# A change to a kernel

A Trainium2 kernel in raw Bass. Each change is traced through the code before it is run; then its result is given, and at the end why.

## The inputs

The reference program's inputs, by name, type and shape:

~~~text
x: float32 [12500, 64]
src: int32 [212500]
dst: int32 [212500]
edge_attr_16: float32 [212500, 16]
L0_gnn_enc_W: float32 [64, 64]
L0_gnn_enc_b: float32 [64]
L0_gnn_msg_W1: float32 [3, 144, 64]
L0_gnn_msg_b1: float32 [3, 64]
L0_gnn_msg_W2: float32 [3, 64, 64]
L0_gnn_msg_b2: float32 [3, 64]
L0_gnn_gru_Wih: float32 [3, 64, 192]
L0_gnn_gru_Whh: float32 [3, 64, 192]
L0_gnn_gru_bih: float32 [3, 192]
L0_gnn_gru_bhh: float32 [3, 192]
L0_gnn_ro_W1: float32 [64, 64]
L0_gnn_ro_b1: float32 [64]
L0_gnn_ro_W2: float32 [64, 64]
L0_gnn_ro_b2: float32 [64]
~~~

## The kernel

This version passes the check below. Parts that the changes do not touch are left out, as marked.

~~~python
import concourse.bass as bass
from concourse import mybir
from contextlib import ExitStack
F32 = mybir.dt.float32
BF16 = mybir.dt.bfloat16
I32 = mybir.dt.int32
U32 = mybir.dt.uint32
ALU = mybir.AluOpType
ACT = mybir.ActivationFunctionType
AX = mybir.AxisListType
LAYERS = 3
HID = 64
EDGE_DIM = 16
NODES = 12500
EDGES = 212500
EDGE_TILES = 8
STEP = EDGE_TILES * 128
STEPS = -(-EDGES // STEP)
WINDOW = 96
FEATS = WINDOW + EDGE_DIM
# ... lines 21 to 40 stand in the diff
def build(nc, io):
    with ExitStack() as ctx:
        def sb(name, shape, dt=F32):
            return ctx.enter_context(nc.sbuf_tensor(name, shape, dt))
        def sem(name):
            return ctx.enter_context(nc.semaphore(name))
        p_tab = [nc.dram_tensor(f"p_tab{l}", [NPAD, HID], F32).ap() for l in range(LAYERS)]
        q_tab = [nc.dram_tensor(f"q_tab{l}", [NWIN, HID], F32).ap() for l in range(LAYERS)]
        range_tab = nc.dram_tensor("range_tab", [2, STEPS], F32).ap()
        ident = sb("ident", [128, 128], BF16)
        zeros = sb("zeros", [128, CHUNK])
        iota_i = sb("iota_i", [128, WINDOW], I32)
        stair_i = sb("stair_i", [1, STEPS], I32)
        stair = sb("stair", [1, STEPS])
# ... lines 55 to 61 stand in the diff
        gate_w = sb("gate_w", [128, LAYERS, 4 * HID])
        deg_w = sb("deg_w", [128, LAYERS, 4 * HID])
        bias_zr = sb("bias_zr", [128, LAYERS])
        bias_hzr = sb("bias_hzr", [128, LAYERS])
        bias_in = sb("bias_in", [HID, LAYERS])
        bias_hn = sb("bias_hn", [128, LAYERS])
        ro_w1 = sb("ro_w1", [128, HID])
        ro_b1 = sb("ro_b1", [HID, 1])
        ro_w2b = sb("ro_w2b", [HID + 1, HID])
        low_high = sb("low_high", [STEPS // 2, 2, 2])
        dst_i = sb("dst_i", [128, STEPS, EDGE_TILES], I32)
        base_all = sb("base_all", [128, STEPS])
        rel = sb("rel", [128, STEPS, EDGE_TILES])
        base_f = sb("base_f", [1, STEPS])
        high_f = sb("high_f", [1, STEPS])
# ... lines 77 to 86 left out
        state = sb("state", [128, NWIN])
        degree = sb("degree", [128, NWIN])
        dst_steps = degree[0:STEPS // 2, 0:2 * STEP].bitcast(I32).rearrange("p (j e) -> p j e", j=2)
        idx = [sb(f"idx{s}", [128, EDGE_TILES], U32) for s in range(GATHER_SLOTS)]
        p_src = [sb(f"p_src{s}", [128, EDGE_TILES, HID]) for s in range(GATHER_SLOTS)]
        hot_t = [sb(f"hot_t{s}", [128, EDGE_TILES, WINDOW], BF16) for s in range(2)]
        hot = [sb(f"hot{s}", [128, EDGE_TILES, WINDOW]) for s in range(2)]
        pick = [sb(f"pick{s}", [128, STEP]) for s in range(2)]
# ... lines 95 to 105 stand in the diff
        diff = sb("diff", [HID, CHUNK])
        zdiff = sb("zdiff", [128, CHUNK])
        h_next = sb("h_next", [128, CHUNK])
        stage = [sb(f"stage{s}", [CPART, 2, 4, HID]) for s in range(2)]
        hid = sb("hid", [HID + 1, CHUNK])
# ... lines 111 to 121 left out
        bank = [ctx.enter_context(nc.psum_tensor(f"bank{i}", [128, 512], F32)) for i in range(5)]
        iota_ps = bank[0][:, 0:WINDOW]
        sum_ps = bank[1]
        zr_ps, n_ps, pq_ps = bank[2], bank[3], bank[4]
        hott_ps = ctx.enter_context(nc.psum_tensor("hott_ps", [128, STEP], BF16))
        pre_ps = [ctx.enter_context(nc.psum_tensor(f"pre_ps{s}", [128, EDGE_TILES, HID], F32)) for s in range(2)]
        consts = sem("consts")
        dst_in = sem("dst_in")
        steps_in = sem("steps_in")
        weights_in = sem("weights_in")
        reduced = sem("reduced")
        range_out = sem("range_out")
        range_in = sem("range_in")
        setup = sem("setup")
# ... lines 136 to 145 stand in the diff
        enc_kept = sem("enc_kept")
        enc_projected = sem("enc_projected")
        enc_staged = sem("enc_staged")
        stored = [sem(f"stored{s}") for s in range(2)]
# ... lines 150 to 165 left out
        chunk_in = sem("chunk_in")
        gates_ps = sem("gates_ps")
        zr_ready = sem("zr_ready")
        gru = sem("gru")
# ... lines 170 to 172 left out
        staged = sem("staged")
        hid_ps = sem("hid_ps")
        hid_ready = sem("hid_ready")
# ... lines 176 to 179 left out
        out_done = sem("out_done")
        def done(k):
            return k + (CREDIT + 1)
# ... lines 183 to 185 left out
            return k + CREDIT
        def arrivals(k, s, each, slots=2):
            return (k - s) * (each // slots) + each
        def cols(c):
# ... lines 190 to 206 stand in the diff
            eng.wait_ge(windows, 1)
            return (eng.value_load(flags[0:1, 0:1], min_val=1, max_val=MAX_PASSES),
                    eng.value_load(flags[0:1, 1:2], min_val=0, max_val=STEPS + MAX_PASSES))
        def run_layer(eng, l, passes, slow, lead=None, front=None, back=None, trail=None, chunk_stage=None, end_pass=None,
                      end_passes=None):
            k0 = 0 if l == 0 else passes * (l * STEPS)
            last = k0 + passes * STEPS - 1
            def part(what, i, k, g, j):
# ... lines 215 to 221 stand in the diff
                    if j + 1 < LOOP_STEPS or not final:
                        part(front, i, k, g, j + 1)
# ... lines 224 to 231 stand in the diff
                part(front, 0, k, g, 0)
                round_of_steps(0, k, g, False, first=True)
                with eng.Fori(1, LOOPS - 1) as i:
                    round_of_steps(i, k, g, with_chunks)
                round_of_steps(LOOPS - 1, k, g, with_chunks, final=True)
                part(trail, LOOPS - 1, k, g, LOOP_STEPS - 1)
            with eng.If(slow == 0):
                one_pass(k0, l * STEPS, True)
            with eng.Else():
                with eng.Fori(0, passes) as w:
                    one_pass(k0 + w * STEPS, 0, False)
                    if end_pass:
                        end_pass(l, w, k0 + w * STEPS + (STEPS - 1))
                if end_passes:
                    end_passes(l)
# ... lines 247 to 256 stand in the diff
        enc_h_ps = [zr_ps, n_ps]
        enc_pq_ps = [pq_ps, sum_ps]
        def pq_view(ps):
            return ps[0:CPART, :].rearrange("p (j t f) -> p j t f", j=4, t=2)
        block = ctx.enter_context(nc.Block())
# ... lines 262 to 302 stand in the diff
            def lead(l, m, k, g, s):
                sp.wait_ge(added, slot_free(k, GATHER_SLOTS))
                settle(sp)
                sp.dma_start(idx[s][:], io["src"][bass.ds(m, 1)].rearrange("o p g -> (o p) g")).then_inc(idx_in[s], 16)
            def front(l, m, k, g, s):
                s = s % 2
                if isinstance(m, int) and m == 0:
                    all_stored(sp, l)
                sp.wait_ge(combined, slot_free(k))
                settle(sp)
                sp.dma_start(pick[s][WINDOW:FEATS, :], io["edge_t"][bass.ds(m, 1)].rearrange("o d e -> (o d) e")).then_inc(edge_in[s], 16)
                base = sp.value_load(base_i[0:1, bass.ds(m, 1)], min_val=0, max_val=NODES)
                sp.dma_start(source[0:WINDOW, l, s, :], q_tab[l][bass.ds(base, WINDOW), :]).then_inc(edge_in[s], 16)
            def end_pass(l, w, k):
                sp.sem_inc(pass_read, 1)
                sp.wait_ge(windows, (passes + 1) * l + w + 2)
                settle(sp)
# ... lines 320 to 326 stand in the diff
                    sp.dma_start(x_rows[:], chunk_rows(io["x_pad"], c)).then_inc(xr_in, 16)
            sp.wait_ge(zero_rows, 16 * LAYERS)
            for l in range(LAYERS):
                run_layer(sp, l, passes, slow, lead, front, None, None, chunk_stage, end_pass, end_passes)
        @block.gpsimd
# ... lines 332 to 346 stand in the diff
                pool.wait_ge(idx_in[s], arrivals(k, s, 16, GATHER_SLOTS))
                pool.wait_ge(added, slot_free(k, GATHER_SLOTS))
                settle(pool)
                for g in range(EDGE_TILES):
                    pool.indirect_dma_start(
                        out=p_src[s][:, g, :], out_offset=None, in_=p_tab[l],
                        in_offset=bass.IndirectOffsetOnAxis(ap=idx[s][:, g:g + 1], axis=0)).then_inc(gathered[s], 16)
            def end_pass(l, w, k):
                pool.wait_ge(added, done(k))
                settle(pool)
                pool.inc_swdge_sem(gathered, [16 * EDGE_TILES * STEPS // GATHER_SLOTS] * GATHER_SLOTS, mode="sub")
                pool.sem_inc(pass_read, 1)
# ... lines 359 to 362 left out
        def _(pe):
            pe.sem_inc(enc_ps, CREDIT)
            pe.sem_inc(enc_projected, CREDIT)
            pe.sem_inc(flipped, CREDIT)
            pe.sem_inc(combined, CREDIT)
# ... lines 368 to 378 stand in the diff
                hn = h_enc[s][:].rearrange("q (p j) -> q j p", j=4)
                for j in range(4):
                    last = nc.tensor.matmul(enc_pq_ps[s][0:CPART, j * 128:(j + 1) * 128], hn[HID:128, j, :],
# ... lines 382 to 395 stand in the diff
                if l:
                    pe.wait_ge(vw_sb, l)
                nc.tensor.matmul(zr_ps[0:HID + 1, 0:3 * HID], w2t_b2[:, l, :], wih[:, l, :], start=True, stop=True).then_inc(vw_ps, 1)
            pe.wait_ge(vw_sb, LAYERS)
            pe.wait_ge(cleared, 1)
            pe.wait_ge(consts, 2)
            pe.wait_ge(enc_staged, done(CHUNKS - 1))
            passes, slow = load_flags(pe)
            def lead(l, m, k, g, s):
                s = s % 2
                pe.wait_ge(hot_t_ready, done(k))
                pe.wait_ge(pick_ready, single_free(k))
                for g in range(EDGE_TILES):
                    last = nc.tensor.transpose(hott_ps[0:WINDOW, g * 128:(g + 1) * 128], hot_t[s][:, g, :], ident[:])
                last.then_inc(flipped, 1)
            def front(l, m, k, g, s):
                s = s % 2
                pe.wait_ge(pick_ready, done(k))
                pe.wait_ge(edge_in[s], arrivals(k, s, 32))
                pe.wait_ge(added, slot_free(k))
                for g in range(EDGE_TILES):
                    last = nc.tensor.matmul(pre_ps[s][:, g, :], pick[s][0:KEDGE, g * 128:(g + 1) * 128],
                                            source[0:KEDGE, l, s, :], start=True, stop=True)
                last.then_inc(combined, 1)
            def back(l, m, k, g, s):
                s = s % 2
                pe.wait_ge(hot_ready, done(k))
                pe.wait_ge(msg_ready, done(k))
                pe.wait_ge(summed, single_free(k))
                for g in range(EDGE_TILES):
# ... lines 426 to 441 stand in the diff
                    if l < LAYERS - 1:
                        pe.wait_ge(staged, n + 1)
                        hn = h_next[:].rearrange("q (p j) -> q j p", j=4)
                        for q in range(4):
                            end = nc.tensor.matmul(pq_ps[0:CPART, q * 128:(q + 1) * 128], hn[HID:128, q, :],
                                                   w1_nodes[HID:128, l + 1, :], start=True, stop=True)
# ... lines 448 to 454 stand in the diff
                    pe.wait_ge(norm, c * NORM_OPS + 1)
                    hv = hid[:].rearrange("q (p j) -> q j p", j=4)
                    for q in range(4):
                        end = nc.tensor.matmul(pq_ps[0:CPART, q * HID:(q + 1) * HID], hv[:, q, :], ro_w2b[:],
                                               start=True, stop=True)
                    end.then_inc(y_ps, 1)
            for l in range(LAYERS):
                if l == LAYERS - 1:
                    pe.wait_ge(staged, CHUNKS * l + 1)
                run_layer(pe, l, passes, slow, lead, front, back, None, chunk_stage)
        @block.scalar
        def _(act):
            for credit in (enc_kept, enc_staged):
                act.sem_inc(credit, CREDIT)
            def enc_chunk(c, s, n_stored):
                act.wait_ge(enc_h, done(c))
                nc.scalar.copy(state[HID:128, cols(c)], h_enc[s][HID:128, :]).then_inc(enc_kept, 1)
                act.wait_ge(enc_projected, done(c))
# ... lines 473 to 486 stand in the diff
                nc.scalar.copy(gate_w[0:HID, l, 0:3 * HID], zr_ps[0:HID, 0:3 * HID])
                nc.scalar.copy(deg_w[HID:HID + 1, l, 0:3 * HID], zr_ps[HID:HID + 1, 0:3 * HID]).then_inc(vw_sb, 1)
            passes, slow = load_flags(act)
            act.wait_ge(cleared, 1)
            act.wait_ge(bias_ready, 1)
            for credit in (pick_ready, msg_ready):
# ... lines 493 to 498 stand in the diff
                act.wait_ge(flipped, done(k))
                act.wait_ge(combined, slot_free(k))
                nc.scalar.copy(pick[s][0:WINDOW, :], hott_ps[0:WINDOW, :]).then_inc(pick_ready, 1)
            def back(l, m, k, g, s):
                s = s % 2
# ... lines 504 to 521 stand in the diff
                if j == 3 and l < LAYERS - 1:
                    act.wait_ge(gru, GRU_OPS * (n + 1) + 1)
# ... lines 524 to 538 stand in the diff
                if j == 7 and l == LAYERS - 1:
                    act.wait_ge(norm, (c + 1) * NORM_OPS + 1)
                    if isinstance(c, int) and c == CHUNKS - 1:
                        act.dma_start(io["out"][c * CHUNK:NODES, :].rearrange("(p j) f -> p j f", j=4),
                                      y_out[0:LAST_PART]).then_inc(out_done, 16)
                    else:
# ... lines 545 to 577 stand in the diff
                op.then_inc(setup, 1)
                dve.wait_ge(setup, chain[0])
            dve.wait_ge(consts, 2)
            nc.vector.tensor_copy(iota_ps, iota_i[:])
            nc.vector.tensor_copy(stair[:], stair_i[:])
# ... lines 583 to 589 stand in the diff
            link(nc.vector.tensor_tensor(spread[:], high_f[:], base_f[:], ALU.subtract))
            nc.vector.tensor_reduce(late_n[:], late[:], AX.X, ALU.add)
            link(nc.vector.tensor_reduce(widest[:], spread[:], AX.X, ALU.max))
            link(nc.vector.tensor_scalar(reach[:], rungs[:], widest[0:1, 0:1], None, ALU.is_le))
            link(nc.vector.tensor_reduce(passes_f[:], reach[:], AX.X, ALU.add))
# ... lines 595 to 606 stand in the diff
            node = iota_ps.unsqueeze(1).to_broadcast([128, EDGE_TILES, WINDOW])
            def lead(l, m, k, g, s):
                s = s % 2
# ... lines 610 to 615 left out
            def back(l, m, k, g, s):
                r, s = s, s % 2
                dve.wait_ge(gathered[r], arrivals(g, r, 16 * EDGE_TILES, GATHER_SLOTS))
                dve.wait_ge(combined, done(k))
                dve.wait_ge(msg_ready, slot_free(k))
                nc.vector.tensor_tensor(pre[s][:], pre_ps[s][:], p_src[r][:], ALU.add).then_inc(added, 1)
            def trail(l, m, k, g, s):
                base = dve.value_load(base_i[0:1, bass.ds(m, 1)], min_val=0, max_val=NODES)
                dve.wait_ge(scattered, done(k))
# ... lines 625 to 627 left out
                nc.vector.tensor_tensor(degree[HID:HID + 1, here], sum_ps[HID:HID + 1, 0:WINDOW],
                                        degree[HID:HID + 1, here], ALU.add).then_inc(summed, 1)
            def end_pass(l, w, k):
                dve.wait_ge(hot_ready, done(k))
                dve.wait_ge(pass_read, (passes * l + w + 1) * 2)
                nc.vector.tensor_scalar(rel[:], rel[:], float(-WINDOW), None, ALU.add)
                nc.vector.tensor_scalar(start_f[:], start_f[:], float(WINDOW), None, ALU.add).then_inc(window_step, 1)
# ... lines 635 to 637 left out
                settle(dve)
            def end_passes(l):
                nc.vector.tensor_tensor(rel[:], dst_i[:], base_all[:].unsqueeze(2).to_broadcast([128, STEPS, EDGE_TILES]), ALU.subtract)
                nc.vector.tensor_copy(start_f[:], base_f[:]).then_inc(window_step, 1)
# ... lines 642 to 648 stand in the diff
                    dve.wait_ge(chunk_in, n + 1)
                    dve.wait_ge(summed, done(last))
# ... lines 651 to 665 stand in the diff
                        dve.wait_ge(h_kept, n + 1)
                    else:
                        dve.wait_ge(hid_ps, c + 1)
                    nc.vector.tensor_tensor(h_next[HID:128, :], n_hi[HID:128, :], zdiff[HID:128, :], ALU.add).then_inc(gru, 1)
                if j == 5 and l == LAYERS - 1:
# ... lines 671 to 673 left out
                    nc.vector.tensor_tensor(y[:], pq_ps[0:CPART, 0:4 * HID].rearrange("p (j f) -> p j f", j=4), x_rows[:], ALU.add).then_inc(norm, 1)
                    dve.wait_ge(norm, n0 + 1)
                    nc.vector.tensor_reduce(ysum[:], y[:], AX.X, ALU.add).then_inc(norm, 1)
                    dve.wait_ge(norm, n0 + 2)
                    nc.vector.tensor_scalar(ymean[:], ysum[:], 1.0 / HID, None, ALU.mult).then_inc(norm, 1)
                    dve.wait_ge(norm, n0 + 3)
                    nc.vector.tensor_tensor(yc[:], y[:], ymean[:].unsqueeze(2).to_broadcast([CPART, 4, HID]), ALU.subtract).then_inc(norm, 1)
                    dve.wait_ge(norm, n0 + 4)
                    nc.vector.tensor_tensor(ysq[:], yc[:], yc[:], ALU.mult).then_inc(norm, 1)
                    dve.wait_ge(norm, n0 + 5)
                    nc.vector.tensor_reduce(vsum[:], ysq[:], AX.X, ALU.add).then_inc(norm, 1)
                    dve.wait_ge(norm, n0 + 6)
                    nc.vector.tensor_scalar(veps[:], vsum[:], 1.0 / HID, EPS, ALU.mult, ALU.add).then_inc(norm, 1)
                if j == 6 and l == LAYERS - 1:
                    n0 = c * NORM_OPS + 1
# ... lines 689 to 698 stand in the diff
                    dve.wait_ge(gru, GRU_OPS * CHUNKS * l + 1)
                run_layer(dve, l, passes, slow, lead, front, back, trail, chunk_stage, end_pass, end_passes)
def kernel(**inputs):
# ... lines 702 to 705 left out
    padded = STEPS * STEP
# ... lines 707 to 710 left out
    src = pad(a["src"], padded).reshape(STEPS, EDGE_TILES, 128)
    dst = pad(a["dst"], padded, NODES)
    edge = pad(a["edge_attr_16"], padded)
    x = pad(a["x"], NPAD)
    def gates(v):
# ... lines 716 to 722 stand in the diff
        "dst_steps": dst.reshape(STEPS // 2, 2, STEP),
        "edge_t": edge.reshape(STEPS, STEP, EDGE_DIM).transpose(0, 2, 1),
        "enc_W": a["enc_W"],
        "enc_b": a["enc_b"][:, None],
        "w1_nodes": np.concatenate([w1[:, :HID], w1[:, HID:2 * HID]], 2).transpose(1, 0, 2),
        "w1_edge": np.concatenate([w1[:, 2 * HID:], a["msg_b1"][:, None]], 1).transpose(1, 0, 2),
        "w2t_b2": np.concatenate([a["msg_W2"], a["msg_b2"][:, None]], 1).transpose(2, 0, 1),
        "wih": gates(a["gru_Wih"]).transpose(1, 0, 2),
# ... lines 731 to 738 left out
    io = {}
    for name, v in arrays.items():
# ... lines 741 to 744 left out
        io[name] = nc.dram_tensor(f"in_{name}", v.shape, dt, kind="ExternalInput").ap()
    io["out"] = nc.dram_tensor("out", (NODES, HID), F32, kind="ExternalOutput").ap()
# ... lines 747 to 749 left out
~~~

## The check

Each version is built for the chip and then run in the instruction-level simulator with its race detector on. The run must end, and the outputs must be finite and agree with the reference within bounds. A version can fail by a data race, a semaphore race, a deadlock, NaN or inf, wrong values, a read of memory that it has not written, or a refusal by the build. The simulator fills memory that was never written with NaN and refuses most reads of bytes that still belong to an earlier tile.

## Change 1, to the kernel above

~~~diff
--- before.py
+++ after.py
@@ -21,20 +21,20 @@
 KEDGE = FEATS + 1
 LOOP_STEPS = 8
 LOOPS = STEPS // LOOP_STEPS
-CHUNK = 448
+CHUNK = 468
 CPART = CHUNK // 4
 CHUNKS = -(-NODES // CHUNK)
-LOOPED = LOOPS - 1
+LOOPED = CHUNKS - 1
+HALF = LOOP_STEPS // 2
 NPAD = CHUNKS * CHUNK
 NWIN = NPAD + WINDOW
 MAX_PASSES = NODES // WINDOW + 1
 LAST_PART = (NODES - (CHUNKS - 1) * CHUNK) // 4
 GATHER_SLOTS = 4
 CREDIT = GATHER_SLOTS
-ENC_SLOT = CHUNKS // 2
-TAIL = [(0, 0), (1, 0), (0, 1), (0, 2), (0, 3), (2, 0), (1, 1), (0, 4), (1, 2), (0, 5), (1, 3), (0, 6),
-        (2, 1), (1, 4), (0, 7), (2, 2), (1, 5), (2, 3), (1, 6), (2, 4), (1, 7), (2, 5), (2, 6), (2, 7)]
-assert CHUNKS - LOOPED == 3
+PAIRS = CHUNKS // 2
+X_PIECES = [(0, 2), (2, 10), (10, CHUNKS)]
+assert CHUNKS == 2 * PAIRS + 1 and LOOPED == LOOPS
 GRU_OPS = 6
 NORM_OPS = 9
 EPS = 1e-5
@@ -55,7 +55,7 @@
         rungs_i = sb("rungs_i", [1, MAX_PASSES], I32)
         rungs = sb("rungs", [1, MAX_PASSES])
         enc_w = sb("enc_w", [HID, HID])
-        enc_b = sb("enc_b", [128, 1])
+        enc_b = sb("enc_b", [HID, 1])
         w1_nodes = sb("w1_nodes", [128, LAYERS, 2 * HID])
         w2t_b2 = sb("w2t_b2", [HID, LAYERS, HID + 1])
         wih = sb("wih", [HID, LAYERS, 3 * HID])
@@ -95,11 +95,10 @@
         source = sb("source", [128, LAYERS, 2, HID])
         pre = [sb(f"pre{s}", [128, EDGE_TILES, HID]) for s in range(2)]
         msg = [sb(f"msg{s}", [128, EDGE_TILES, HID + 1]) for s in range(2)]
-        x_t = [sb(f"x_t{s}", [HID, CHUNK]) for s in range(2)]
-        chunk = [sb(f"chunk{s}", [128, CHUNK]) for s in range(2)]
-        h_enc = chunk
-        chunk_deg = [sb(f"chunk_deg{s}", [128, CHUNK]) for s in range(2)]
-        zr = [sb(f"zr{s}", [128, CHUNK]) for s in range(2)]
+        h_enc = [sb(f"h_enc{s}", [128, CHUNK]) for s in range(2)]
+        chunk = sb("chunk", [128, CHUNK])
+        chunk_deg = sb("chunk_deg", [128, CHUNK])
+        zr = sb("zr", [128, CHUNK])
         rn = sb("rn", [HID, CHUNK])
         npre = sb("npre", [HID, CHUNK])
         n_hi = sb("n_hi", [128, CHUNK])
@@ -136,10 +135,11 @@
         vw_ps = sem("vw_ps")
         vw_sb = sem("vw_sb")
         zero_rows = sem("zero_rows")
+        zeroed = sem("zeroed")
         cleared = sem("cleared")
         sums_clear = sem("sums_clear")
         bias_ready = sem("bias_ready")
-        xt_in = [sem(f"xt_in{s}") for s in range(2)]
+        x_in = [sem(f"x_in{q}") for q in range(len(X_PIECES))]
         enc_in = sem("enc_in")
         enc_ps = sem("enc_ps")
         enc_h = sem("enc_h")
@@ -190,17 +190,11 @@
             return bass.ds(c * CHUNK, CHUNK)
         def before(l, c):
             return c + l * CHUNKS
-        gate_ps = [[zr_ps, n_ps], [ps[:].rearrange("p t f -> p (t f)") for ps in pre_ps]]
-        def two_slots(c):
-            return int(isinstance(c, int) and c >= LOOPED)
-        def stored_before(l, c, s):
-            if s == 0:
-                return 32 * (min(c, LOOPED) + ENC_SLOT + (LOOPED + 1) * l if isinstance(c, int)
-                             else c + (ENC_SLOT + (LOOPED + 1) * l))
-            return 32 * (ENC_SLOT + 2 * l + (c - LOOPED) // 2)
+        def stored_before(l, c):
+            return 32 * (c + (PAIRS + 1 + CHUNKS * l))
         def all_stored(eng, l):
-            eng.wait_ge(stored[0], 32 * (ENC_SLOT + (LOOPED + 1) * l))
-            eng.wait_ge(stored[1], 32 * (ENC_SLOT + 2 * l))
+            eng.wait_ge(stored[0], 32 * (PAIRS + 1 + CHUNKS * l))
+            eng.wait_ge(stored[1], 32 * PAIRS)
         def settle(eng):
             eng.sem_inc(pace, 1)
         def load_flags(eng):
@@ -215,7 +209,7 @@
                 if what:
                     n = i * LOOP_STEPS + j
                     what(l, n, k + n, g + n, j % GATHER_SLOTS)
-            def round_of_steps(i, k, g, with_chunk, first=False, final=False):
+            def round_of_steps(i, k, g, with_chunks, first=False, final=False):
                 for j in range(LOOP_STEPS):
                     if j + 2 < LOOP_STEPS or not final:
                         part(lead, i, k, g, j + 2)
@@ -224,8 +218,13 @@
                     if j or not first:
                         part(trail, i, k, g, j - 1)
                     part(back, i, k, g, j)
-                    if with_chunk and chunk_stage:
-                        chunk_stage(l, j, i - 1, 0, k + i * LOOP_STEPS - 1)
+                    if with_chunks and chunk_stage:
+                        if not final:
+                            chunk_stage(l, j, i - 1, k + i * LOOP_STEPS - 1)
+                        else:
+                            half = j // HALF
+                            for stage_n in range(2 * (j % HALF), 2 * (j % HALF) + 2):
+                                chunk_stage(l, stage_n, i - 1 + half, k + i * LOOP_STEPS + half * HALF - 1)
             def one_pass(k, g, with_chunks):
                 part(lead, 0, k, g, 0)
                 part(lead, 0, k, g, 1)
@@ -247,10 +246,10 @@
                 if chunk_stage:
                     with eng.Fori(0, LOOPED) as c:
                         for j in range(LOOP_STEPS):
-                            chunk_stage(l, j, c, 0, last)
+                            chunk_stage(l, j, c, last)
             if chunk_stage:
-                for n, j in TAIL:
-                    chunk_stage(l, j, LOOPED + n, (LOOPED + n) % 2, last)
+                for j in range(LOOP_STEPS):
+                    chunk_stage(l, j, LOOPED, last)
         def chunk_rows(table, c):
             rows = table.rearrange("(c p j) f -> c p j f", p=CPART, j=4)
             return rows[bass.ds(c, 1)].rearrange("o p j f -> (o p) j f")
@@ -262,41 +261,24 @@
         @block.sync
         def _(sp):
             sp.dma_start(enc_w[:], io["enc_W"]).then_inc(enc_in, 16)
-            sp.dma_start(enc_b[HID:128, :], io["enc_b"]).then_inc(enc_in, 16)
+            sp.dma_start(enc_b[:], io["enc_b"]).then_inc(enc_in, 16)
             sp.dma_start(w1_nodes[HID:128], io["w1_nodes"]).then_inc(enc_in, 16)
-            for s in range(2):
-                sp.dma_start(x_t[s][:], io["x_t"][s]).then_inc(xt_in[s], 16)
-            sp.dma_start(dst_steps, io["dst_steps"]).then_inc(steps_in, 16)
+            for q, (first, end) in enumerate(X_PIECES):
+                piece = slice(first * CHUNK, end * CHUNK)
+                sp.dma_start(state[0:HID, piece], io["x_t"][:, piece]).then_inc(x_in[q], 16)
+                if q == 0:
+                    sp.dma_start(dst_steps, io["dst_steps"]).then_inc(steps_in, 16)
             sp.dma_start(dst_i[:], io["dst"]).then_inc(dst_in, 16)
-            sp.dma_start(w2t_b2[:], io["w2t_b2"]).then_inc(weights_in, 16)
-            sp.dma_start(wih[:], io["wih"]).then_inc(weights_in, 16)
-            sp.wait_ge(reduced, 1)
-            with nc.allow_non_contiguous_dma(reason="two numbers for each partition, once"):
-                for k in range(2):
-                    sp.dma_start(range_tab[k:k + 1, :].rearrange("o (p j) -> (o p) j", j=2),
-                                 low_high[:, k, :]).then_inc(range_out, 16)
-            sp.wait_ge(range_out, 32)
-            sp.dma_start(base_all[:], range_tab[0:1, :].to_broadcast([128, STEPS])).then_inc(range_in, 16)
-            sp.dma_start(base_f[:], range_tab[0:1, :]).then_inc(range_in, 16)
-            sp.dma_start(high_f[:], range_tab[1:2, :]).then_inc(range_in, 16)
-            with sp.Fori(0, ENC_SLOT - 1) as i:
+            def enc_store(c, s):
+                sp.wait_ge(enc_staged, done(c))
+                settle(sp)
+                sp.dma_start(chunk_rows(p_tab[0], c), stage[s][:, 0]).then_inc(stored[s], 16)
+                sp.dma_start(chunk_rows(q_tab[0][0:NPAD, :], c), stage[s][:, 1]).then_inc(stored[s], 16)
+            with sp.Fori(0, PAIRS) as i:
                 for s in range(2):
-                    sp.wait_ge(enc_ps, done(i * 2 + s))
-                    settle(sp)
-                    sp.dma_start(x_t[s][:], io["x_t"][bass.ds(i * 2 + s + 2, 1)].rearrange("o f n -> (o f) n")).then_inc(xt_in[s], 16)
-            sp.wait_ge(setup, 1)
-            sp.dma_start(gate_w[HID:128, :, 0:2 * HID], io["whh"][:, :, 0:2 * HID]).then_inc(weights_in, 16)
-            sp.dma_start(gate_w[HID:128, :, 3 * HID:4 * HID], io["whh"][:, :, 2 * HID:3 * HID]).then_inc(weights_in, 16)
-            sp.dma_start(bias_zr[:], io["bih"][0:128, :]).then_inc(weights_in, 16)
-            sp.dma_start(bias_hzr[:], io["bhh"][0:128, :]).then_inc(weights_in, 16)
-            sp.dma_start(bias_in[:], io["bih"][128:192, :]).then_inc(weights_in, 16)
-            sp.dma_start(bias_hn[HID:128, :], io["bhh"][128:192, :]).then_inc(weights_in, 16)
-            sp.dma_start(ro_w1[HID:128, :], io["ro_W1"]).then_inc(weights_in, 16)
-            sp.dma_start(ro_b1[:], io["ro_b1"]).then_inc(weights_in, 16)
-            sp.dma_start(ro_w2b[:], io["ro_w2b"]).then_inc(weights_in, 16)
-            for s in range(2):
-                sp.dma_start(source[WINDOW:KEDGE, :, s, :], io["w1_edge"]).then_inc(weights_in, 16)
-            sp.wait_ge(cleared, 1)
+                    enc_store(i * 2 + s, s)
+            enc_store(CHUNKS - 1, 0)
+            sp.wait_ge(zeroed, 1)
             for l in range(LAYERS):
                 sp.dma_start(q_tab[l][NPAD:NWIN, :], zeros[0:WINDOW, 0:HID]).then_inc(zero_rows, 16)
             passes, slow = load_flags(sp)
@@ -320,7 +302,7 @@
             def end_passes(l):
                 sp.wait_ge(windows, (passes + 1) * (l + 1) + 1)
                 settle(sp)
-            def chunk_stage(l, j, c, s, last):
+            def chunk_stage(l, j, c, last):
                 if l == LAYERS - 1 and j == 2:
                     sp.wait_ge(norm, c * NORM_OPS + 1)
                     settle(sp)
@@ -332,15 +314,40 @@
         def _(pool):
             nc.gpsimd.memset(ident[:], 1.0).then_inc(consts, 1)
             nc.gpsimd.iota(iota_i[:], pattern=[[1, WINDOW]], base=0, channel_multiplier=0)
-            nc.gpsimd.iota(stair_i[:], pattern=[[CHUNK, LOOPS], [0, LOOP_STEPS]], base=0, channel_multiplier=0)
+            final = (LOOPS - 1) * LOOP_STEPS
+            nc.gpsimd.iota(stair_i[:, 0:final], pattern=[[CHUNK, LOOPS - 1], [0, LOOP_STEPS]], base=0, channel_multiplier=0)
+            nc.gpsimd.iota(stair_i[:, final:STEPS], pattern=[[CHUNK, 2], [0, HALF]], base=(LOOPS - 1) * CHUNK,
+                           channel_multiplier=0)
             nc.gpsimd.iota(rungs_i[:], pattern=[[WINDOW, MAX_PASSES]], base=0, channel_multiplier=0)
             pool.wait_ge(consts, 1)
             nc.gpsimd.affine_select(out=ident[:], in_=ident[:], compare_op=ALU.is_equal, fill=0.0, base=0,
                                     pattern=[[-1, 128]], channel_multiplier=1).then_inc(consts, 1)
+            pool.dma_start(w2t_b2[:], io["w2t_b2"]).then_inc(weights_in, 16)
+            pool.dma_start(wih[:], io["wih"]).then_inc(weights_in, 16)
+            pool.dma_start(bias_zr[:], io["bih"][0:128, :]).then_inc(weights_in, 16)
+            pool.dma_start(bias_hzr[:], io["bhh"][0:128, :]).then_inc(weights_in, 16)
+            pool.dma_start(bias_in[:], io["bih"][128:192, :]).then_inc(weights_in, 16)
+            pool.dma_start(bias_hn[HID:128, :], io["bhh"][128:192, :]).then_inc(weights_in, 16)
+            pool.wait_ge(reduced, 1)
+            with nc.allow_non_contiguous_dma(reason="two numbers for each partition, once"):
+                for k in range(2):
+                    pool.dma_start(range_tab[k:k + 1, :].rearrange("o (p j) -> (o p) j", j=2),
+                                   low_high[:, k, :]).then_inc(range_out, 16)
+            pool.dma_start(ro_w1[HID:128, :], io["ro_W1"]).then_inc(weights_in, 16)
+            pool.dma_start(ro_b1[:], io["ro_b1"]).then_inc(weights_in, 16)
+            pool.wait_ge(range_out, 32)
+            pool.dma_start(base_all[:], range_tab[0:1, :].to_broadcast([128, STEPS])).then_inc(range_in, 16)
+            pool.dma_start(base_f[:], range_tab[0:1, :]).then_inc(range_in, 16)
+            pool.dma_start(high_f[:], range_tab[1:2, :]).then_inc(range_in, 16)
+            pool.dma_start(ro_w2b[:], io["ro_w2b"]).then_inc(weights_in, 16)
+            for s in range(2):
+                pool.dma_start(source[WINDOW:KEDGE, :, s, :], io["w1_edge"]).then_inc(weights_in, 16)
+            pool.wait_ge(setup, 1)
+            pool.dma_start(gate_w[HID:128, :, 0:2 * HID], io["whh"][:, :, 0:2 * HID]).then_inc(weights_in, 16)
+            pool.dma_start(gate_w[HID:128, :, 3 * HID:4 * HID], io["whh"][:, :, 2 * HID:3 * HID]).then_inc(weights_in, 16)
             pool.wait_ge(consts, 2)
-            nc.gpsimd.memset(state[0:HID, :], 0.0).then_inc(sums_clear, 1)
+            nc.gpsimd.memset(state[0:HID, NPAD:NWIN], 0.0).then_inc(sums_clear, 1)
             pool.wait_ge(sums_clear, 1)
-            pool.wait_ge(reduced, 1)
             nc.gpsimd.memset(degree[HID:HID + 1, :], 0.0).then_inc(sums_clear, 1)
             passes, slow = load_flags(pool)
             def lead(l, m, k, g, s):
@@ -368,11 +375,10 @@
             pe.sem_inc(scattered, CREDIT)
             pe.sem_inc(projected, 1)
             pe.sem_inc(hid_ps, 1)
-            def enc_hidden(c, s, n_in):
-                pe.wait_ge(xt_in[s], n_in)
+            def enc_hidden(c, s):
                 pe.wait_ge(enc_h, slot_free(c))
                 settle(pe)
-                nc.tensor.matmul(enc_h_ps[s][HID:128, 0:CHUNK], enc_w[:], x_t[s][:], start=True, stop=True).then_inc(enc_ps, 1)
+                nc.tensor.matmul(enc_h_ps[s][0:HID, 0:CHUNK], enc_w[:], state[0:HID, cols(c)], start=True, stop=True).then_inc(enc_ps, 1)
             def enc_project(c, s):
                 pe.wait_ge(enc_h, done(c))
                 pe.wait_ge(enc_staged, slot_free(c))
@@ -382,14 +388,20 @@
                                             w1_nodes[HID:128, 0, :], start=True, stop=True)
                 last.then_inc(enc_projected, 1)
             pe.wait_ge(enc_in, 48)
-            for c in range(2):
-                enc_hidden(c, c, 16)
-            with pe.Fori(0, ENC_SLOT - 1) as i:
-                for s in range(2):
-                    enc_project(i * 2 + s, s)
-                    enc_hidden(i * 2 + s + 2, s, i * 16 + 32)
-            for c in (CHUNKS - 2, CHUNKS - 1):
-                enc_project(c, c % 2)
+            for q, (first, end) in enumerate(X_PIECES):
+                pe.wait_ge(x_in[q], 16)
+                if q == 0:
+                    enc_hidden(0, 0)
+                    enc_hidden(1, 1)
+                else:
+                    with pe.Fori(first // 2, end // 2) as i:
+                        for s in range(2):
+                            enc_project(i * 2 + (s - 2), s)
+                            enc_hidden(i * 2 + s, s)
+            enc_project(CHUNKS - 3, 0)
+            enc_hidden(CHUNKS - 1, 0)
+            enc_project(CHUNKS - 2, 1)
+            enc_project(CHUNKS - 1, 0)
             pe.wait_ge(weights_in, 16 * 13)
             for l in range(LAYERS):
                 pe.wait_ge(enc_h, done(CHUNKS - 1))
@@ -426,16 +438,16 @@
                     last = nc.tensor.matmul(sum_ps[0:HID + 1, 0:WINDOW], msg[s][:, g, :], hot[s][:, g, :],
                                             start=(g == 0), stop=(g == EDGE_TILES - 1))
                 last.then_inc(scattered, 1)
-            def chunk_stage(l, j, c, s, last):
+            def chunk_stage(l, j, c, last):
                 n = before(l, c)
                 if j == 0:
                     pe.wait_ge(chunk_in, n + 1)
                     if l == LAYERS - 1:
-                        pe.wait_ge(hid_ready, c + 1 - two_slots(c))
-                    for ps, g in zip(gate_ps[s], (0, 2 * HID)):
-                        nc.tensor.matmul(ps[:, 0:CHUNK], gate_w[:, l, g:g + 128], chunk[s][:], start=True, stop=False)
+                        pe.wait_ge(hid_ready, c + 1)
+                    for ps, g in ((zr_ps, 0), (n_ps, 2 * HID)):
+                        nc.tensor.matmul(ps[:, 0:CHUNK], gate_w[:, l, g:g + 128], chunk[:], start=True, stop=False)
                         end = nc.tensor.matmul(ps[:, 0:CHUNK], deg_w[HID:HID + 1, l, g:g + 128],
-                                               chunk_deg[s][HID:HID + 1, :], start=False, stop=True)
+                                               chunk_deg[HID:HID + 1, :], start=False, stop=True)
                     end.then_inc(gates_ps, 1)
                 if j == 3:
                     pe.wait_ge(gru, GRU_OPS * (n + 1) + 1)
@@ -448,7 +460,7 @@
                         end.then_inc(projected, 1)
                     else:
                         settle(pe)
-                        nc.tensor.matmul(gate_ps[s][0][0:HID, 0:CHUNK], ro_w1[HID:128, :], h_next[HID:128, :],
+                        nc.tensor.matmul(zr_ps[0:HID, 0:CHUNK], ro_w1[HID:128, :], h_next[HID:128, :],
                                          start=True, stop=True).then_inc(hid_ps, 1)
                 if j == 4 and l == LAYERS - 1:
                     pe.wait_ge(hid_ready, c + 2)
@@ -473,14 +485,12 @@
                 if n_stored is not None:
                     act.wait_ge(stored[s], n_stored)
                 nc.scalar.copy(stage[s][:].rearrange("p t j f -> p j t f"), pq_view(enc_pq_ps[s])).then_inc(enc_staged, 1)
-                act.wait_ge(enc_staged, done(c))
-                act.dma_start(chunk_rows(p_tab[0], c), stage[s][:, 0]).then_inc(stored[s], 16)
-                act.dma_start(chunk_rows(q_tab[0][0:NPAD, :], c), stage[s][:, 1]).then_inc(stored[s], 16)
             for c in range(2):
                 enc_chunk(c, c, None)
-            with act.Fori(1, ENC_SLOT) as i:
+            with act.Fori(1, PAIRS) as i:
                 for s in range(2):
                     enc_chunk(i * 2 + s, s, i * 32)
+            enc_chunk(CHUNKS - 1, 0, PAIRS * 32)
             act.wait_ge(setup, 1)
             for l in range(LAYERS):
                 act.wait_ge(vw_ps, l + 1)
@@ -493,6 +503,7 @@
                 act.sem_inc(credit, CREDIT)
             for credit in (staged, h_kept, hid_ready):
                 act.sem_inc(credit, 1)
+            act.sem_inc(out_done, 16)
             act.wait_ge(enc_kept, done(CHUNKS - 1))
             def lead(l, m, k, g, s):
                 s = s % 2
@@ -504,18 +515,18 @@
                 act.wait_ge(added, done(k))
                 act.wait_ge(scattered, slot_free(k))
                 nc.scalar.activation(msg[s][:, :, 0:HID], pre[s][:], ACT.Relu).then_inc(msg_ready, 1)
-            def chunk_stage(l, j, c, s, last):
+            def chunk_stage(l, j, c, last):
                 n = before(l, c)
                 if j == 0:
                     act.wait_ge(summed, done(last))
-                    act.wait_ge(gru, (n - two_slots(c)) * GRU_OPS + 1)
+                    act.wait_ge(gru, n * GRU_OPS + 1)
                     if l:
                         act.wait_ge(h_kept, CHUNKS * l + 1)
-                    nc.scalar.copy(chunk[s][:], state[:, cols(c)])
-                    nc.scalar.copy(chunk_deg[s][HID:HID + 1, :], degree[HID:HID + 1, cols(c)]).then_inc(chunk_in, 1)
+                    nc.scalar.copy(chunk[:], state[:, cols(c)])
+                    nc.scalar.copy(chunk_deg[HID:HID + 1, :], degree[HID:HID + 1, cols(c)]).then_inc(chunk_in, 1)
                 if j == 1:
                     act.wait_ge(gates_ps, n + 1)
-                    nc.scalar.activation(zr[s][:], gate_ps[s][0][:, 0:CHUNK], ACT.Sigmoid, bias=bias_zr[:, l:l + 1]).then_inc(zr_ready, 1)
+                    nc.scalar.activation(zr[:], zr_ps[:, 0:CHUNK], ACT.Sigmoid, bias=bias_zr[:, l:l + 1]).then_inc(zr_ready, 1)
                 if j == 2:
                     act.wait_ge(gru, GRU_OPS * n + 4)
                     nc.scalar.activation(n_hi[HID:128, :], npre[:], ACT.Tanh, bias=bias_in[:, l:l + 1]).then_inc(n_ready, 1)
@@ -524,15 +535,15 @@
                     nc.scalar.copy(state[HID:128, cols(c)], h_next[HID:128, :]).then_inc(h_kept, 1)
                 if j == 4 and l < LAYERS - 1:
                     act.wait_ge(projected, n + 2)
-                    act.wait_ge(stored[s], stored_before(l, c, s))
-                    nc.scalar.copy(stage[s][:].rearrange("p t j f -> p j t f"), pq_view(pq_ps)).then_inc(staged, 1)
+                    act.wait_ge(stored[0], stored_before(l, c))
+                    nc.scalar.copy(stage[0][:].rearrange("p t j f -> p j t f"), pq_view(pq_ps)).then_inc(staged, 1)
                     act.wait_ge(staged, n + 2)
-                    act.dma_start(chunk_rows(p_tab[l + 1], c), stage[s][:, 0]).then_inc(stored[s], 16)
-                    act.dma_start(chunk_rows(q_tab[l + 1][0:NPAD, :], c), stage[s][:, 1]).then_inc(stored[s], 16)
+                    act.dma_start(chunk_rows(p_tab[l + 1], c), stage[0][:, 0]).then_inc(stored[0], 16)
+                    act.dma_start(chunk_rows(q_tab[l + 1][0:NPAD, :], c), stage[0][:, 1]).then_inc(stored[0], 16)
                 if j == 4 and l == LAYERS - 1:
                     act.wait_ge(hid_ps, c + 2)
                     act.wait_ge(norm, c * NORM_OPS + 1)
-                    nc.scalar.activation(hid[0:HID, :], gate_ps[s][0][0:HID, 0:CHUNK], ACT.Relu, bias=ro_b1[:]).then_inc(hid_ready, 1)
+                    nc.scalar.activation(hid[0:HID, :], zr_ps[0:HID, 0:CHUNK], ACT.Relu, bias=ro_b1[:]).then_inc(hid_ready, 1)
                 if j == 6 and l == LAYERS - 1:
                     act.wait_ge(norm, c * NORM_OPS + 8)
                     nc.scalar.activation(sd[:], veps[:], ACT.Sqrt).then_inc(sd_ready, 1)
@@ -545,33 +556,33 @@
                         act.dma_start(chunk_rows(io["out"][0:(CHUNKS - 1) * CHUNK, :], c), y_out[:]).then_inc(out_done, 16)
             for l in range(LAYERS):
                 run_layer(act, l, passes, slow, lead, None, back, None, chunk_stage)
-            act.wait_ge(out_done, 16 * CHUNKS)
+            act.wait_ge(out_done, 16 * (CHUNKS + 1))
         @block.vector
         def _(dve):
             for credit in (enc_h, hot_t_ready, hot_ready, added, summed):
                 dve.sem_inc(credit, CREDIT)
             dve.sem_inc(gru, 1)
             dve.sem_inc(norm, 1)
+            nc.vector.memset(zeros[:], 0.0).then_inc(zeroed, 1)
             nc.vector.memset(gate_w[:], 0.0)
             nc.vector.memset(deg_w[:], 0.0).then_inc(setup, 1)
-            dve.wait_ge(steps_in, 16)
-            nc.vector.tensor_reduce(low_high[:, 0, :], dst_steps, AX.X, ALU.min)
-            nc.vector.tensor_reduce(low_high[:, 1, :], dst_steps, AX.X, ALU.max).then_inc(reduced, 1)
-            nc.vector.memset(zeros[:], 0.0)
-            nc.vector.memset(hid[HID:HID + 1, :], 1.0)
-            for s in range(2):
-                nc.vector.memset(pick[s][WINDOW:128, :], 1.0)
-                last = nc.vector.memset(msg[s][:], 1.0)
-            last.then_inc(cleared, 1)
+            dve.wait_ge(enc_in, 48)
+            dve.wait_ge(zeroed, 1)
             def enc_chunk(c, s):
                 dve.wait_ge(enc_ps, done(c))
                 dve.wait_ge(enc_kept, slot_free(c))
                 dve.wait_ge(enc_projected, slot_free(c))
-                nc.vector.tensor_scalar(h_enc[s][HID:128, :], enc_h_ps[s][HID:128, 0:CHUNK], enc_b[HID:128, :],
+                nc.vector.tensor_scalar(h_enc[s][HID:128, :], enc_h_ps[s][0:HID, 0:CHUNK], enc_b[:],
                                         None, ALU.add).then_inc(enc_h, 1)
-            dve.wait_ge(enc_in, 48)
+                nc.vector.tensor_copy(state[0:HID, cols(c)], zeros[0:HID, :]).then_inc(sums_clear, 1)
             for c in range(2):
                 enc_chunk(c, c)
+            dve.wait_ge(steps_in, 16)
+            nc.vector.tensor_reduce(low_high[:, 0, :], dst_steps, AX.X, ALU.min)
+            nc.vector.tensor_reduce(low_high[:, 1, :], dst_steps, AX.X, ALU.max).then_inc(reduced, 1)
+            with dve.Fori(1, 5) as i:
+                for s in range(2):
+                    enc_chunk(i * 2 + s, s)
             chain = [1]
             def link(op):
                 chain[0] += 1
@@ -583,7 +594,6 @@
             link(nc.vector.tensor_copy(rungs[:], rungs_i[:]))
             dve.wait_ge(dst_in, 16)
             dve.wait_ge(range_in, 48)
-            nc.vector.tensor_tensor(rel[:], dst_i[:], base_all[:].unsqueeze(2).to_broadcast([128, STEPS, EDGE_TILES]), ALU.subtract)
             nc.vector.tensor_copy(start_f[:], base_f[:])
             nc.vector.tensor_scalar(base_i[:], base_f[:], float(NODES), None, ALU.min)
             nc.vector.tensor_tensor(late[:], base_f[:], stair[:], ALU.is_lt)
@@ -595,12 +605,20 @@
             link(nc.vector.scalar_tensor_tensor(slow_f[:], passes_f[:], -1.0, late_n[:], ALU.add, ALU.add))
             nc.vector.tensor_copy(flags[0:1, 0:1], passes_f[:])
             nc.vector.tensor_copy(flags[0:1, 1:2], slow_f[:]).then_inc(windows, 1)
-            with dve.Fori(1, ENC_SLOT) as i:
+            with dve.Fori(5, PAIRS) as i:
                 for s in range(2):
                     enc_chunk(i * 2 + s, s)
+            enc_chunk(CHUNKS - 1, 0)
+            nc.vector.tensor_tensor(rel[:], dst_i[:], base_all[:].unsqueeze(2).to_broadcast([128, STEPS, EDGE_TILES]), ALU.subtract)
+            nc.vector.memset(hid[HID:HID + 1, :], 1.0)
+            for s in range(2):
+                nc.vector.memset(pick[s][WINDOW:128, :], 1.0)
+                last = nc.vector.memset(msg[s][:], 1.0)
+            last.then_inc(cleared, 1)
             dve.wait_ge(weights_in, 16 * 13)
             nc.vector.tensor_tensor(bias_zr[:], bias_zr[:], bias_hzr[:], ALU.add).then_inc(bias_ready, 1)
-            dve.wait_ge(sums_clear, 2)
+            dve.wait_ge(sums_clear, 2 + CHUNKS)
+            dve.wait_ge(cleared, 1)
             passes, slow = load_flags(dve)
             def rel_of(m):
                 return rel[:, bass.ds(m, 1), :].rearrange("p o g -> p (o g)").unsqueeze(2).to_broadcast([128, EDGE_TILES, WINDOW])
@@ -642,7 +660,7 @@
                 nc.vector.tensor_scalar(base_i[:], base_f[:], float(NODES), None, ALU.min).then_inc(windows, 1)
                 dve.wait_ge(windows, (passes + 1) * (l + 1) + 1)
                 settle(dve)
-            def chunk_stage(l, j, c, s, last):
+            def chunk_stage(l, j, c, last):
                 n = before(l, c)
                 g0 = GRU_OPS * n + 1
                 if j == 1:
@@ -651,15 +669,15 @@
                     nc.vector.tensor_copy(state[0:HID, cols(c)], zeros[0:HID, :])
                     nc.vector.tensor_copy(degree[HID:HID + 1, cols(c)], zeros[HID:HID + 1, :]).then_inc(gru, 1)
                     dve.wait_ge(zr_ready, n + 1)
-                    nc.vector.scalar_tensor_tensor(rn[:], gate_ps[s][1][HID:128, 0:CHUNK], bias_hn[HID:128, l:l + 1], zr[s][HID:128, :],
+                    nc.vector.scalar_tensor_tensor(rn[:], n_ps[HID:128, 0:CHUNK], bias_hn[HID:128, l:l + 1], zr[HID:128, :],
                                                    ALU.add, ALU.mult).then_inc(gru, 1)
                     dve.wait_ge(gru, g0 + 2)
-                    nc.vector.tensor_tensor(npre[:], gate_ps[s][1][0:HID, 0:CHUNK], rn[:], ALU.add).then_inc(gru, 1)
+                    nc.vector.tensor_tensor(npre[:], n_ps[0:HID, 0:CHUNK], rn[:], ALU.add).then_inc(gru, 1)
                 if j == 2:
                     dve.wait_ge(n_ready, n + 1)
-                    nc.vector.tensor_tensor(diff[:], chunk[s][HID:128, :], n_hi[HID:128, :], ALU.subtract).then_inc(gru, 1)
+                    nc.vector.tensor_tensor(diff[:], chunk[HID:128, :], n_hi[HID:128, :], ALU.subtract).then_inc(gru, 1)
                     dve.wait_ge(gru, g0 + 4)
-                    nc.vector.tensor_tensor(zdiff[HID:128, :], zr[s][0:HID, :], diff[:], ALU.mult).then_inc(gru, 1)
+                    nc.vector.tensor_tensor(zdiff[HID:128, :], zr[0:HID, :], diff[:], ALU.mult).then_inc(gru, 1)
                     dve.wait_ge(gru, g0 + 5)
                     if l < LAYERS - 1:
                         dve.wait_ge(projected, n + 1)
@@ -689,10 +707,7 @@
                     dve.wait_ge(sd_ready, c + 1)
                     nc.vector.reciprocal(rstd[:], sd[:]).then_inc(norm, 1)
                     dve.wait_ge(norm, n0 + 8)
-                    if isinstance(c, int) and c == 0:
-                        pass
-                    else:
-                        dve.wait_ge(out_done, c * 16)
+                    dve.wait_ge(out_done, c * 16 + 16)
                     nc.vector.tensor_tensor(y_out[:], yc[:], rstd[:].unsqueeze(2).to_broadcast([CPART, 4, HID]), ALU.mult).then_inc(norm, 1)
             for l in range(LAYERS):
                 if l:
@@ -716,7 +731,7 @@
         return v.reshape(v.shape[:-1] + (3, HID))[..., [1, 0, 2], :].reshape(v.shape)
     w1 = a["msg_W1"]
     arrays = {
-        "x_t": x.reshape(CHUNKS, CHUNK, HID).transpose(0, 2, 1),
+        "x_t": x.T,
         "x_pad": x,
         "src": src.transpose(0, 2, 1),
         "dst": dst.reshape(STEPS, EDGE_TILES, 128).transpose(2, 0, 1),
~~~

### Trace

1. Inventory, in diff order.
 - Constants: CHUNK 468, CPART 117, LOOPED, HALF, PAIRS and X_PIECES are set.
 - `enc_b` moves to partitions 0-63.
 - `x_t` is dropped. `h_enc` becomes its own pair, and `chunk`, `chunk_deg` and `zr` become single.
 - Semaphores `zeroed` and `x_in` arrive.
 - `stored_before` and `all_stored` are recounted, and stage[1] serves only the encoder.
 - The last round carries two chunks; `TAIL` becomes one chunk.
 - SP: x goes into `state[0:HID]`, the encoder stores move here, the small loads leave, and `wait_ge(cleared, 1)` becomes `wait_ge(zeroed, 1)`.
 - Pool: new `stair_i` patterns, all weight loads, the range round trip, and a smaller memset of `state`.
 - PE: the encoder reads `state`; gate matmuls use single buffers.
 - ACT: encoder stores leave, chunk 26 is added, and `out_done` gets a credit.
 - DVE: `zeros` is first, the encoder clears `state`, and the `hid`, `pick` and `msg` memsets move after chunk 26.
 - Host: `x_t` is `x.T`.

2. Constants. STEPS is ceil(212500/1024) = 208 and LOOPS is 26. CHUNKS is ceil(12500/468) = 27, so PAIRS is 13, 2·13+1 = 27, and LOOPED = 26 = LOOPS. Both asserts hold. NPAD is 12636 and NWIN 12732. LAST_PART is (12500−12168)/4 = 83. A chunk is 1872 bytes, within one 2 KiB bank. SBUF: eight 1792-byte buffers become five of 1872, so space shrinks there and grows only slightly elsewhere.

3. PE encoder order. Hidden 0 and 1 come first. `Fori(1, 5)` projects 0-7 and computes hidden 2-9. `Fori(5, 13)` projects 8-23 and computes hidden 10-25. Then come project 24, hidden 26, project 25 and project 26. Every chunk is covered once. Piece 1 ends at column 4680, which is chunk 10's start, so the `x_in` waits match their readers.

4. Does the clear of `state[0:HID, cols(c)]` overtake the matmul reading it? DVE waits `enc_ps` at done(c) first, which the matmul itself increments. Pool's memset covers only columns 12636-12731, outside the x pieces. No overlap. The tensor_scalar reads PSUM partitions 0-63 with `enc_b` at 0-63, and the result at 64-127 is the same kind of shift `rn` already makes.

5. Stores. ACT's chunk 2i+s waits for `stored[s]` at 32i. Chunk 26 waits for 13·32 = 416, the even chunks 0-24. SP issues each pair after `enc_staged` done(c). After the encoder stored[0] is 32·14 = 448 and stored[1] is 416, equal to `all_stored` for l = 0. Layer 0, chunk 0 asks 448 and chunk 26 asks 448+832 = 1280. These counts agree with the stores issued.

6. Pool loads: 6 before `reduced`, then 2, 1, 2 (source) and 2 (gate_w) make 13, matching `16 * 13`. The gate_w loads follow `setup` 1, after the memset. `range_out` 32 and `range_in` 48 are full totals. There is no cycle: DVE produces `reduced` after chunks 0 and 1, which need no Pool DMA.

7. `sums_clear` now has two sources, yet Pool waits for 1. Can different increments meet it? Pool passed `wait_ge(reduced, 1)` earlier, and on DVE's queue (strict FIFO per the Trainium skill's PSUM page) the clears of chunks 0 and 1 precede that reduction. So the first increment is always chunk 0's, and the wait is already met on every schedule. The only other wait is 29, the total. The wait no longer proves Pool's own memset done, but the next memset writes `degree`, a different tensor. Untidy, but with no ambiguous outcome.

8. Last round. j = 0-3 runs chunk 24 with last = k+199; j = 4-7 runs chunk 25 with last = k+203, and the trail of step 203 is issued before chunk 25's first stage. The stair gives 25·468 to steps 200-203 and 26·468 to 204-207, so later edges cannot touch a chunk already consumed. Chunk 26 runs after the loop. `out_done` with a 16 credit: chunk c waits 16c+16, and the end waits 16·28. Consistent.

9. One wait that left with removed lines: SP's `wait_ge(cleared, 1)`. What did it guard? In `front`, SP issues `sp.dma_start(pick[s][WINDOW:FEATS, :], ...)`, writing partitions 96-111, while DVE does `nc.vector.memset(pick[s][WINDOW:128, :], 1.0)` on 96-127. The same bytes are written twice, and the edge data must land second.

10. Is another path present from that memset to SP's first `front`? Each wait SP passes:
 - `enc_staged` done(26) comes from ACT's copy of PE's projection of chunk 26, which needs `enc_h` from DVE's tensor_scalar of chunk 26. The pick memsets are issued after that.
 - `zeroed` comes from DVE's first memset.
 - `windows` 1 comes before DVE's chunks 10-26.
 - `zero_rows` covers SP's own DMAs behind `zeroed`.
 - `added` in `lead` for the first steps is met by DVE's CREDIT at its start.
 - `all_stored(sp, 0)` is 448 and 416, again chunk 26's encoder stores.
 - `combined` slot_free(0) and slot_free(1) are at or below CREDIT = 4, given by PE at its start; the definition of slot_free is left out, but its two-slot use with done(k) = k+5 implies k+3.
 None follows `cleared`. PE, ACT and DVE wait for `cleared`, but SP consumes nothing from them afterwards before steps 0 and 1.

11. How does it play out? After chunk 26's tensor_scalar, DVE still has the state copy, a 1664-element `rel` subtraction, the `hid` memset and then the two pick memsets with msg between them. SP meanwhile waits through a projection, a copy and a DMA of roughly 2 µs. The memset may well win in time, leaving values correct, but no semaphore orders it. If the DMA wins, the memset replaces edge features by 1.0. Both pick[0] and pick[1] are exposed, at steps 0 and 1.

12. Remaining movers. The `hid` and `msg` memsets are consumed by PE and ACT, both behind `cleared`. `source[0:WINDOW]` loads do not overlap `source[WINDOW:KEDGE]`. `rel` is read only on DVE behind its own `cleared` wait.

13. Weighing. Counts, shapes and progress hold. The one fault is the write-after-write on `pick` partitions 96-111 between DVE's memset and SP's edge load, unordered on every schedule, so a race detector should report it whichever lands first. The `sums_clear` sharing is the smaller risk. Forecast: a data race at layer 0's first edge load.

Verdict before the run: it fails with a data race (chance of passing: 9 in 100).

### Result

The version failed with a data race.

~~~text
RaceCondition: Single-core race (core 0)
WRITE(pick0) without proper synchronization with prior op WRITE(pick0) which is DVE instruction #76, but this WRITE is only synchronized with DVE instructions through #72. The current op is SDMA packets on HWDGE queue of SP (qSPDynamicHW) engines 0,1,2,3,4,5,6,7,8,9,10,11,12,13,14,15 (#67 on engine 0).
Prior Instruction I-17804 : DVE Memset out=[dt.float32@pick0_set+98304:[[1024, 32], [1, 1024]]] mode=Const constant=1065353216 
Current Instruction I-131 :  SP DMACopy out=[dt.float32@pick0_set+98304:[[1024, 16], [1, 1024]]] in=[dt.float32@in_edge_t_set:[[1024, 16], [1, 1024]]] queue=qSPDynamicHW mode=Copy oob_is_err=True cce_op=AluOpType.bypass single_packet=False ant_dge_precooked=True  update:S[edge_in0]+=16
~~~

## Trying a fix

Steps 9 and 10 found it. The prior write, DVE #76, is the `pick0` memset. SP's coverage ends at #72, chunk 26's `tensor_scalar`; the current op is `front`'s edge load, #67 on engine 0. SP must wait for `cleared` before `run_layer`, which covers `pick1` too.

~~~diff
--- before.py
+++ after.py
@@ -309,4 +309,5 @@
                     sp.dma_start(x_rows[:], chunk_rows(io["x_pad"], c)).then_inc(xr_in, 16)
             sp.wait_ge(zero_rows, 16 * LAYERS)
+            sp.wait_ge(cleared, 1)
             for l in range(LAYERS):
                 run_layer(sp, l, passes, slow, lead, front, None, None, chunk_stage, end_pass, end_passes)
~~~

`cleared` is raised by the last `msg` memset, behind both `pick` memsets on DVE, so both edge loads become ordered. No deadlock follows: SP has already issued the encoder stores and zero rows, and DVE needs nothing later from SP to reach `cleared`. No count or space changes. The remaining risk is a second fault in the new last round, the shared `sums_clear` or the moved loads, which the traced counts make unlikely. Chance of passing: 87 in 100.

The patched version passed the check.

The pass confirms that ordering SP behind `cleared` closes the reported race and that the added wait causes no deadlock; the patched version was not run on a chip. The patch cures the fault and keeps the change. The wait also holds back the `idx` loads of the first two `lead` calls, which do not need it. It could instead stand where `zeroed` is awaited, at the cost of holding back the zero-row stores too.

## Why change 1 failed

The rule comes from the message and the code: a DMA that overwrites bytes an engine other than its issuer has written needs a wait that follows that write. Before the change, SP's `sp.wait_ge(cleared, 1)` stood ahead of the zero-row stores, and so ahead of every edge load. `zeroed` orders only the memset of `zeros`.

A chip is exposed too. If the load lands first, 1.0 replaces edge features. How often that would happen is not run.

The trace in hindsight. The forecast was right: steps 9 and 10 decided the case. One slip in step 10: `all_stored` at 448 and 416 is called "again chunk 26's encoder stores", but only 448 on `stored[0]` is chunk 26's; 416 on `stored[1]` ends with chunk 25. Neither set of stores waits for the memset, so nothing changes. Step 1 also gives Pool "all weight loads", but `enc_w`, `enc_b` and `w1_nodes` are still loaded by SP; step 6 counts only the 13 that Pool issues, and that count is right. Step 10 inferred `slot_free` from a left-out definition. The patched version keeps the `sums_clear` sharing of step 7 and passed. That agrees with its argument: the increments that Pool's wait does not count are ordered after chunk 0's, which it does count.

To carry over. When initialising writes move later or a consumer's wait is swapped for one on an earlier event, list every buffer the old wait covered, including those the consumer overwrites by DMA, and find a remaining wait that follows each write.
